# A change to a kernel

A Trainium2 kernel in raw Bass. Each change is traced through the code before it is run; then its result is given, and at the end why.

## The inputs

From the reference program:

~~~python
kernel_name = 'mk_sandwich_d1_jaxref_r8_59b23c'
~~~

The reference program's inputs, by name, type and shape:

~~~text
L0_attn_x: float32 [2, 1024, 128]
L0_attn_Wq: float32 [128, 128]
L0_attn_Wk: float32 [128, 128]
L0_attn_Wv: float32 [128, 128]
L0_attn_Wg: float32 [128, 128]
L0_attn_Wgk1: float32 [128, 16]
L0_attn_Wgk2: float32 [16, 128]
L0_attn_bgk2: float32 [128]
L0_attn_gamma: float32 [128]
L0_attn_beta: float32 [128]
L0_attn_Wout: float32 [128, 128]
L0_ffn_Wqkv: float32 [6, 128, 3072]
L0_ffn_q_scale: float32 [6, 64]
L0_ffn_k_scale: float32 [6, 64]
L0_ffn_Wo: float32 [6, 1024, 128]
L0_ffn_ln_g: float32 [6, 128]
L0_ffn_ln_b: float32 [6, 128]
L0_ffn_W1: float32 [6, 128, 682]
L0_ffn_b1: float32 [6, 682]
L0_ffn_W2: float32 [6, 341, 128]
L0_ffn_b2: float32 [6, 128]
~~~

## The kernel

This version passes the check below. Parts that the changes do not touch are left out, as marked.

~~~python
from contextlib import ExitStack
import concourse.bass as bass
from concourse import mybir
F32 = mybir.dt.float32
BF16 = mybir.dt.bfloat16
F32R = mybir.dt.float32r
I32 = mybir.dt.int32
ALU = mybir.AluOpType
ACT = mybir.ActivationFunctionType
AX_X = mybir.AxisListType.X
P = 128
DIM = 128
BATCH = 2
LENGTH = 1024
POS = LENGTH // P
ROWS = BATCH * POS
GLA_HEADS = 16
GLA_DH = 8
RANK = 16
DEPTH = 6
HEADS = 16
DH = 64
PAIRS = HEADS // 2
INNER = HEADS * DH
HALF = DH // 2
WIN = 32
KEYS = 2 * WIN
HIDDEN = int(DIM * 4 * 2 / 3)
CHUNKS = [(c * P, min(P, HIDDEN - c * P)) for c in range((HIDDEN + P - 1) // P)]
NCH = len(CHUNKS)
QK_SCALE = 8.0
EPS = 1e-5
MASKED = -1e30
TILES = ROWS * DEPTH
BANK = 512
WINDOWS = P // WIN
BLOCKS = 4 * WINDOWS
RSQRT_SEED = 0x5F3759DF
SMALL_LOADED = 16 * (3 + 6 + 2 + 2 * NCH + 1)
def wait(eng, sem, value):
    if not (isinstance(value, int) and value <= 0):
        eng.wait_ge(sem, value)
class Tile:
    def __init__(self, pair, seq):
        self.pair, self.seq = pair, seq
    def lag(self, n):
        d = self.seq - n
        return Tile(self.pair + d // 2, d % 2)
    @property
    def index(self):
        return self.pair * 2 + self.seq
    @property
    def pos(self):
        return self.pair % POS
    @property
    def layer(self):
        return self.pair // POS
    @property
    def live(self):
        return not isinstance(self.pair, int) or 0 <= self.index < TILES
def at(ap, index, size=1):
    return bass.ds(index * size, size)
def build(nc, x, Wq_rep, Wk_rep, Wv, Wg, Wgk1, Wgk2, bgk2, gamma, beta, Wout,
          Wqkv, q_scale, k_scale, Wo, ln_g, ln_b, W1, b1, W2, b2, rope, mask, first, out):
    ctx = ExitStack()
    with ctx:
        def sem(name, stack=ctx):
            return stack.enter_context(nc.semaphore(name))
        def sb(name, shape, dt=F32, stack=ctx):
            return stack.enter_context(nc.sbuf_tensor(name, shape, dt))
        X = sb("X", [P, BATCH, POS, DIM])
# ... lines 72 to 75 left out
        PS = ctx.enter_context(nc.psum_tensor("PS", [P, 8 * BANK], F32))
        def bank(j, n=1):
            return PS[:, j * BANK:(j + n) * BANK]
# ... lines 79 to 87 left out
def phase_one(nc, stack, new_sem, new_sb, bank, env):
    X, X1, ident, minus_half, eps = (env[k] for k in ("X", "X1", "ident", "minus_half", "eps"))
    x_ready, const_ready = env["x_ready"], env["const_ready"]
    def sem(name):
        return new_sem(name, stack)
    def sb(name, shape, dt=F32):
        return new_sb(name, shape, dt, stack)
    T = BATCH * LENGTH
    NB = T // BANK
# ... lines 97 to 119 left out
    rstd = sb("rstd1", [P, ROWS])
    mask_in = sb("mask_in", [P, POS, WINDOWS * KEYS])
    resident = env["resident"]
    loaded = sem("p1_loaded")
# ... lines 124 to 151 left out
    LOOPS = [(b, kk) for kk in range(GLA_DH) for b in range(BATCH)]
    x1f = X1[:, :, :, :].rearrange("p b n d -> p (b n) d")
    xf = X[:, :, :, :].rearrange("p b n d -> p (b n) d")
    with nc.Block() as block:
        @block.sync
        def _(sp):
            for b in range(BATCH):
                sp.dma_start(X1[:, b], env["x"][b].rearrange("(n t) d -> t n d", t=P)).then_inc(x_loaded[b], 16)
            for dst, src in ((wv[:, :], env["Wv"]), (wk[:, :, :], env["Wk_rep"]), (wq[:, :, :], env["Wq_rep"]),
                             (wgk1[:, :], env["Wgk1"]), (wgk2[:, :], env["Wgk2"]),
                             (bgk[:, :], env["bgk2"].rearrange("(p o) -> p o", o=1)),
                             (wg[:, :], env["Wg"]), (wout[:, :], env["Wout"]),
                             (gam[:, :], env["gamma"].rearrange("(p o) -> p o", o=1)),
                             (bet[:, :], env["beta"].rearrange("(p o) -> p o", o=1))):
                sp.dma_start(dst, src).then_inc(loaded, 16)
            resident["load_first"](sp, mask_in)
        ALL_LOADED = 16 * 10
        @block.gpsimd
        def _(pool):
            nc.gpsimd.memset(ident[:, :], 0.0).then_inc(pool_self, 1)
            nc.gpsimd.memset(minus_half[:, :], -0.5).then_inc(const_ready, 1)
            nc.gpsimd.memset(eps[:, :], EPS).then_inc(const_ready, 1)
            pool.wait_ge(pool_self, 1)
            nc.gpsimd.affine_select(out=ident[:, :], in_=ident[:, :], compare_op=ALU.not_equal, fill=1.0,
                                    base=0, pattern=[[-1, P]], channel_multiplier=1).then_inc(const_ready, 1)
            pool.wait_ge(const_ready, 3)
            steps = [1]
            def inverse_deviation(k):
                for b in range(BATCH):
                    s = slice(b * POS, (b + 1) * POS)
                    pool.wait_ge(moments, BATCH * k + b + 1)
                    nc.gpsimd.tensor_tensor(rstd[:, s], mv[:, s, 1], eps[:, s], ALU.add).then_inc(pool_self, 1)
                    steps[0] += 1
                    pool.wait_ge(pool_self, steps[0])
                    nc.gpsimd.tensor_tensor(rstd[:, s], rstd[:, s], minus_half[:, s], ALU.pow).then_inc(rstd_ready, 1)
            inverse_deviation(0)
            nc.gpsimd.tensor_copy(resident["ident16"][:, :], ident[:, :]).then_inc(const_ready, 1)
            nc.gpsimd.memset(resident["qbd"][:, :, :, :, :], 0.0).then_inc(const_ready, 1)
            nc.gpsimd.memset(resident["pT"][:, :, :, :, :], 0.0).then_inc(const_ready, 1)
            pool.wait_ge(resident["small_loaded"], SMALL_LOADED)
            nc.gpsimd.tensor_copy(resident["masks"][:, :, :], mask_in[:, :, :]).then_inc(const_ready, 1)
            for i, (b, kk) in enumerate(LOOPS):
                pool.wait_ge(read_done, i + 1)
                dst = oT[:, b * LENGTH:(b + 1) * LENGTH]
                if kk == 0:
                    nc.gpsimd.tensor_copy(dst, sq[:, i % 2, :]).then_inc(summed, 1)
                else:
                    pool.wait_ge(summed, i - 1)
                    nc.gpsimd.tensor_tensor(dst, dst, sq[:, i % 2, :], ALU.add).then_inc(summed, 1)
            for k in (1, 2, 3):
                inverse_deviation(k)
        @block.tensor
        def _(pe):
            def turn(src, tiles_ready, use, base):
                for j in range(NB):
                    for i in range(4):
                        pe.wait_ge(tiles_ready, base + 4 * j + i + 1)
                        last = nc.tensor.transpose(bank(j)[:, i * P:(i + 1) * P], src(4 * j + i), ident[:, :])
                    last.then_inc(turned, 1)
# ... lines 211 to 303 left out
        def _(dve):
            links = [0]
            def link(ins):
                links[0] += 1
                ins.then_inc(dve_self, 1)
                dve.wait_ge(dve_self, links[0])
            def take_moments(b, src):
                for t in tiles(b):
                    last = nc.vector.bn_stats(stats[:, t, :], src(t))
                link(last)
                for t in tiles(b):
                    last = nc.vector.bn_aggr(mv[:, t, :], stats[:, t, :])
                last.then_inc(moments, 1)
            def tiles(b):
                return range(b * POS, (b + 1) * POS)
            def deviation_ready(k, b):
                dve.wait_ge(rstd_ready, BATCH * k + b + 1)
            def normalise(dst, src, t):
                return nc.vector.tensor_scalar(dst, src, mv[:, t, 0:1], rstd[:, t:t + 1], ALU.subtract, ALU.mult)
            for b in range(BATCH):
                dve.wait_ge(x_loaded[b], 16)
# ... lines 325 to 340 left out
            def key_times_value(i):
                b = LOOPS[i][0]
                dve.wait_ge(krep_done, i + 1)
                nc.vector.tensor_tensor(kv[:, i % 2, :], bank(4 * (i % 2), 2), vT[:, b * LENGTH:(b + 1) * LENGTH],
                                        ALU.mult).then_inc(krep_used, 1)
            key_times_value(0)
            dve.wait_ge(gate_ready, NB)
            for i, (b, kk) in enumerate(LOOPS):
                dve.wait_ge(krep_used, i + 1)
                nc.vector.tensor_tensor_scan(st[:, i % 2, :], gate[:, b * LENGTH:(b + 1) * LENGTH], kv[:, i % 2, :],
                                             0.0, ALU.mult, ALU.add).then_inc(scanned, 1)
                if i + 1 < len(LOOPS):
                    key_times_value(i + 1)
# ... lines 354 to 357 left out
                nc.vector.tensor_tensor(sq[:, i % 2, :], bank(4 * (i % 2) + 2, 2), st[:, i % 2, :],
                                        ALU.mult).then_inc(read_done, 1)
            def o(t):
                return bank(t // 4)[:, (t % 4) * P:(t % 4 + 1) * P]
# ... lines 362 to 369 left out
            for j in range(NB):
                s = slice(j * BANK, (j + 1) * BANK)
                dve.wait_ge(turned_out, NB + j + 1)
                nc.vector.tensor_tensor(xnT[:, s], xnT[:, s], za[:, s], ALU.mult).then_inc(mixed, 1)
            def y(t):
                return bank(4 + t // 4)[:, (t % 4) * P:(t % 4 + 1) * P]
# ... lines 376 to 390 left out
def phase_two_residents(env, sem, sb):
# ... lines 392 to 401 left out
    ropes = sb("ropes", [P, POS, 4 * DH])
    masks = sb("masks", [P, POS, WINDOWS * KEYS], BF16)
    first = sb("first", [P, POS])
    ident16 = sb("ident16", [P, P], BF16)
# ... lines 406 to 411 left out
        def src(w, l):
            return w[l] if isinstance(l, int) else w[bass.ds(l, 1)].squeeze(0)
        def load_wkq(l):
            sp.dma_start(wkq[:, 0:INNER], src(Wqkv, l)[:, INNER:2 * INNER]).then_inc(wkq_in, 16)
            sp.dma_start(wkq[:, INNER:2 * INNER], src(Wqkv, l)[:, 0:INNER]).then_inc(wkq_in, 16)
        def load_wv(l):
            sp.dma_start(wv[:, :], src(Wqkv, l)[:, 2 * INNER:3 * INNER]).then_inc(wv_in, 16)
        def load_wo(l):
            sp.dma_start(wo[:, :, :], src(Wo, l).rearrange("(h p) d -> p h d", p=P)).then_inc(wo_in, 16)
        def load_w1(l):
            sp.dma_start(w1[:, :], src(W1, l)).then_inc(w1_in, 16)
        def load_w2(l):
            whole = HIDDEN // P
            sp.dma_start(w2[:, 0:whole, :],
                         src(W2, l)[0:whole * P, :].rearrange("(c p) d -> p c d", p=P)).then_inc(w2_in, 16)
            sp.dma_start(w2[0:HIDDEN - whole * P, whole, :],
                         src(W2, l)[whole * P:HIDDEN, :]).then_inc(w2_in, 16)
        return load_wkq, load_wv, load_wo, load_w1, load_w2
    def load_first(sp, mask_in):
# ... lines 431 to 433 left out
        def small_load(dst, src):
            small.append(1)
            sp.dma_start(dst, src, allow_slow_non_contiguous=True).then_inc(small_loaded, 16)
# ... lines 437 to 439 left out
        for n, name in ((0, "k_scale"), (2, "q_scale")):
            sc = env[name].rearrange("(o l) e -> o l e", o=1).to_broadcast([P, DEPTH, DH])
            small_load(scales[:, :, n, :], sc)
            small_load(scales[:, :, n + 1, 0:HALF], sc[:, :, HALF:DH])
# ... lines 444 to 446 left out
        for part in range(2):
            for c, (c0, m) in enumerate(CHUNKS):
                o = part * HIDDEN + c0
                small_load(b1_all[0:m, part, c, :], env["b1"][:, o:o + m].rearrange("l d -> d l"))
        small_load(b2_all[:, :, :], env["b2"].rearrange("(o l) d -> o l d", o=1).to_broadcast([P, DEPTH, DIM]))
        assert 16 * len(small) == SMALL_LOADED
    return locals()
def phase_two(nc, stack, new_sem, new_sb, bank, env):
    X, ident, minus_half, eps = (env[k] for k in ("X", "ident", "minus_half", "eps"))
    x_ready = env["x_ready"]
    def sem(name):
        return new_sem(name, stack)
    def sb(name, shape, dt=F32):
        return new_sb(name, shape, dt, stack)
# ... lines 461 to 470 left out
    W_CHUNKS = 3 * INNER // BANK
# ... lines 472 to 483 left out
    vs = [sb(f"vs{b}", [P, INNER]) for b in range(2)]
    mx = sb("mx", [P, BLOCKS])
    ex = sb("ex", [P, BLOCKS, KEYS])
    es = sb("es", [P, BLOCKS])
    er = sb("er", [P, BLOCKS])
    pn = sb("pn", [P, BLOCKS, KEYS])
    warm = sb("warm", [P, 1])
    oT = sb("o_T", [P, PAIRS, P])
    xmid = [sb(f"xmid{b}", [P, DIM]) for b in range(2)]
    xf = [sb(f"xf{b}", [P, P + 1]) for b in range(2)]
    stats = sb("stats2", [P, 6])
    mv = sb("mv2", [P, 2])
    rstd = sb("rstd2", [P, 1])
    vareps = sb("vareps", [P, 1])
    xn = sb("xn2", [P, DIM])
    xnT = sb("xnT2", [P, P])
    ge = sb("ge", [P, NCH, P])
    u = sb("u", [P, NCH, P])
    xm2 = sb("xm2", [P, DIM])
    init = sem("init")
    wkq_in, wv_in, wo_in, w1_in, w2_in = (env["resident"][k + "_in"] for k in ("wkq", "wv", "wo", "w1", "w2"))
    w_rounded, w_split = sem("w_rounded"), sem("w_split")
    x_rounded, x_split = sem("x_rounded"), sem("x_split")
    xcur_ready = sem("xcur_ready")
    rope_ready = sem("rope_ready")
    xp_done = sem("xp_done")
    xs_halo = sem("xs_halo")
    xs_ready = sem("xs_ready")
    k_done, q_done, v_done = sem("k_done"), sem("q_done"), sem("v_done")
    k_sq, q_sq, v_out = sem("k_sq"), sem("q_sq"), sem("v_out")
    k_prod, q_prod = sem("k_prod"), sem("q_prod")
    norm_chain = sem("norm_chain")
    sq_halved = sem("sq_halved")
    norm_ready = sem("norm_ready")
    k_sum, q_sum = sem("k_sum"), sem("q_sum")
    k_hat, q_hat = sem("k_hat"), sem("q_hat")
    k_halo = sem("k_halo")
    tk_done, tq_done, tk_out, tq_out = sem("tk_done"), sem("tq_done"), sem("tk_out"), sem("tq_out")
    s_done = sem("s_done")
    max_ready = sem("max_ready")
    d_ready = sem("d_ready")
    exp_done = sem("exp_done")
    sum_chain = sem("sum_chain")
    p_ready = sem("p_ready")
    pt_done, pt_out = sem("pt_done"), sem("pt_out")
    v_halo = [sem(f"v_halo{b}") for b in range(2)]
    v_shifted = [sem(f"v_shifted{b}") for b in range(2)]
    pv_done, o_out = sem("pv_done"), sem("o_out")
    warmed = sem("warmed")
    wo_done = sem("wo_done")
    xmid_ready = sem("xmid_ready")
    f1_done, xf_halo, xf_ready, f2_done = sem("f1_done"), sem("xf_halo"), sem("xf_ready"), sem("f2_done")
    ln_chain = sem("ln_chain")
    ln_moments = sem("ln_moments")
    eps_added = sem("eps_added")
    rstd_ready = sem("rstd_ready")
    xn_ready = sem("xn_ready")
    f3_done = sem("f3_done")
    xnT_ready = sem("xnT_ready")
    gate_done, up_done = sem("gate_done"), sem("up_done")
    gelu_done = sem("gelu_done")
    u_ready = sem("u_ready")
    y2_done = sem("y2_done")
    bias_added = sem("bias_added")
    TAIL = 4
    HEAD_STEPS = range(-1, 6)
    LOOP_PAIRS = (3, (TILES - 2) // 2)
    TAIL_STEPS = range(2 * LOOP_PAIRS[1], TILES + TAIL)
    def run(engine, step, new_layer=None):
        def both(pair):
            step(Tile(pair, 0))
            step(Tile(pair, 1))
        if new_layer is not None:
            new_layer(0)
        for s in HEAD_STEPS:
            step(Tile(s // 2, s % 2))
        if new_layer is None:
            with engine.Fori(*LOOP_PAIRS) as pair:
                both(pair)
        else:
            with engine.Fori(LOOP_PAIRS[0], POS) as pair:
                both(pair)
            with engine.Fori(1, DEPTH - 1) as l:
                new_layer(l)
                with engine.Fori(0, POS) as n:
                    both(l * POS + n)
            new_layer(DEPTH - 1)
# ... lines 571 to 574 left out
    def weights(chunk):
        w, c = (wkq, chunk) if chunk < 2 * INNER // BANK else (wv, chunk - 2 * INNER // BANK)
        return w[:, c * BANK:(c + 1) * BANK]
    def wide(ap, n=HEADS):
        return ap.unsqueeze(1).to_broadcast([P, n, ap.shape[-1]])
    def col(ap, index):
        return ap[:, index:index + 1] if isinstance(index, int) else ap[:, bass.ds(index, 1)]
    def tile_of(ap, index):
        return ap[:, index, :] if isinstance(index, int) else ap[:, bass.ds(index, 1), :].squeeze(1)
    T_BANKS = {"k": (4, 6), "q": (5, 7)}
    Y2_BANK = 4
    S_BANK = 5
    LN_BANK = 7
    WO_BANK = 4
    GATE_BANK = 4
    with nc.Block() as block:
# ... lines 591 to 593 left out
            def halo(a):
                sp.wait_ge(pv_done, (a.index - 1) * 2)
                sp.dma_start(vs[a.seq][0:WIN, :], vn[a.seq][P - WIN:P, :]).then_inc(v_halo[a.seq], 16)
            def shift(a):
                sp.wait_ge(v_out, (a.index + 1) * 2)
                sp.dma_start(vs[a.seq][WIN:P, :], vn[a.seq][0:P - WIN, :]).then_inc(v_shifted[a.seq], 16)
            def pair_of_tiles(pair):
                for seq in range(2):
                    halo(Tile(pair, seq))
                    shift(Tile(pair, seq))
            for seq in range(2):
                shift(Tile(0, seq))
            with nc.sync.Fori(1, POS - 1) as pair:
                pair_of_tiles(pair)
            with nc.sync.Fori(1, DEPTH) as l:
                pair_before, first_pair, second_pair = l * POS - 1, l * POS, l * POS + 1
                sp.wait_ge(w_split, l * W_CHUNKS)
                load_wkq(l)
                load_wv(l)
                pair_of_tiles(pair_before)
                pair_of_tiles(first_pair)
                sp.wait_ge(wo_done, l * ROWS)
                load_wo(l)
                halo(Tile(second_pair, 0))
                shift(Tile(second_pair, 0))
                sp.wait_ge(gate_done, l * ROWS)
                load_w1(l)
                halo(Tile(second_pair, 1))
                sp.wait_ge(y2_done, l * ROWS)
                load_w2(l)
                shift(Tile(second_pair, 1))
                with nc.sync.Fori(2, POS - 1) as n:
                    pair_of_tiles(first_pair + n)
            pair_of_tiles(TILES // 2 - 1)
        INIT = 10
        @block.gpsimd
        def _(pool):
            for buf in (xs[0], xs[1], xf[0], xf[1]):
                nc.gpsimd.memset(buf[:, P:P + 1], 0.0).then_inc(init, 1)
            for buf in kT:
                nc.gpsimd.memset(buf[:, :, P:P + WIN], 0.0).then_inc(init, 1)
            nc.gpsimd.memset(warm[:, :], 0.0).then_inc(init, 1)
            nc.gpsimd.memset(one[:, :], 1.0).then_inc(init, 1)
            for buf in vs:
                nc.gpsimd.memset(buf[0:WIN, :], 0.0).then_inc(init, 1)
            pool.wait_ge(small_loaded, SMALL_LOADED)
            def inverse_deviation(f):
                pool.wait_ge(ln_moments, f.index + 1)
                nc.gpsimd.tensor_tensor(vareps[:, :], mv[:, 1:2], eps[:, 0:1], ALU.add).then_inc(eps_added, 1)
                pool.wait_ge(eps_added, f.index + 1)
                nc.gpsimd.tensor_tensor(rstd[:, :], vareps[:, :], minus_half[:, 0:1], ALU.pow).then_inc(rstd_ready, 1)
            def step(now):
                nxt, a, f = now.lag(-1), now, now.lag(3)
                if nxt.live:
                    pool.wait_ge(x_ready, nxt.index + 1)
                    wait(pool, xp_done, nxt.index)
                    nc.gpsimd.tensor_copy(xcur[:, :], tile_of(X[:, nxt.seq], nxt.pos)).then_inc(xcur_ready, 1)
                    wait(pool, q_prod, nxt.index - 1)
                    sc = scales[:, :, :, :].rearrange("p l a e -> p l (a e)")
                    nc.gpsimd.tensor_tensor(turn_tab[nxt.seq][:, :, :].rearrange("p a e -> p (a e)"),
                                            tile_of(ropes, nxt.pos), tile_of(sc, nxt.layer),
                                            ALU.mult).then_inc(rope_ready, 1)
                if a.live:
                    k, q = kq[a.seq][:, 0], kq[a.seq][:, 1]
                    pool.wait_ge(k_prod, a.index + 1)
                    nc.gpsimd.tensor_tensor(k, k, kq_sin[:, 0], ALU.add).then_inc(k_sum, 1)
                    for n, square in enumerate((k_sq, q_sq)):
                        pool.wait_ge(square, a.index + 1)
                        part = sqr[:, n * HEADS:(n + 1) * HEADS, :]
                        nc.gpsimd.tensor_tensor(part[:, :, 0:HALF], part[:, :, 0:HALF], part[:, :, HALF:DH],
                                                ALU.add).then_inc(sq_halved, 1)
                    if f.live:
                        inverse_deviation(f)
                if nxt.live:
                    pool.wait_ge(xs_ready, nxt.index + 1)
                    wait(pool, v_done, (nxt.index - 1) * 2)
                    whole = xs[nxt.seq][:, 0:P]
                    nc.gpsimd.tensor_tensor(x_hi[nxt.seq][:, :], whole, one[:, :].to_broadcast([P, P]),
                                            ALU.mult).then_inc(x_rounded, 1)
                    pool.wait_ge(x_rounded, nxt.index + 1)
                    nc.gpsimd.tensor_tensor(x_lo[nxt.seq][:, :], whole, x_hi[nxt.seq][:, :].bitcast(F32),
                                            ALU.subtract).then_inc(x_split, 1)
                if a.live:
                    pool.wait_ge(q_prod, a.index + 1)
                    nc.gpsimd.tensor_tensor(q, q, kq_sin[:, 1], ALU.add).then_inc(q_sum, 1)
                if f.live and not a.live:
                    inverse_deviation(f)
                if a.live:
                    pool.wait_ge(norm_ready, a.index + 1)
                    for n, (summed, hat) in enumerate(((k_sum, k_hat), (q_sum, q_hat))):
                        pool.wait_ge(summed, a.index + 1)
                        for j in range(2):
                            part = kq[a.seq][:, n, 8 * j:8 * j + 8]
                            by = inv[:, n * HEADS + 8 * j:n * HEADS + 8 * j + 8]
                            nc.gpsimd.tensor_tensor(part, part, by.unsqueeze(2).to_broadcast([P, 8, DH]),
                                                    ALU.mult).then_inc(hat, 1)
            run(nc.gpsimd, step)
        @block.tensor
        def _(pe):
            pe.wait_ge(init, INIT)
            pe.wait_ge(small_loaded, SMALL_LOADED)
            def project(a, b, chunk):
                columns = slice(chunk * BANK, (chunk + 1) * BANK)
                hi, lo = x_hi[a.seq][:, :], x_lo[a.seq][:, :]
                nc.tensor.matmul(bank(b), hi, w_hi[:, columns], start=True, stop=False)
                nc.tensor.matmul(bank(b), hi, w_lo[:, columns], start=False, stop=False)
                return nc.tensor.matmul(bank(b), lo, w_hi[:, columns], start=False, stop=True)
            def turn(dst, src):
                return nc.tensor.transpose(dst, src, ident[:, :])
            def step(now):
                nxt, a, t, w, f, g = (now.lag(n) for n in (-1, 0, 1, 2, 3, 4))
                if a.live:
                    pe.wait_ge(x_split, a.index + 1)
                    wait(pe, v_out, a.index * 2)
                    for n, done in enumerate((k_done, q_done)):
                        if n == 1:
                            wait(pe, o_out, (a.index - 1) * 2)
                            if not w.live:
                                wait(pe, q_prod, a.index)
                        pe.wait_ge(w_split, a.layer * W_CHUNKS + 2 * n + 2)
                        for j in (2 * n, 2 * n + 1):
                            last = project(a, j, j)
                        last.then_inc(done, 1)
                if g.live:
                    pe.wait_ge(u_ready, g.index + 1)
                if t.live:
                    for n, (name, ready, done) in enumerate((("k", k_hat, tk_done), ("q", q_hat, tq_done))):
                        for j in range(2):
                            pe.wait_ge(ready, t.index * 2 + j + 1)
                            for i in range(4):
# ... lines 724 to 735 left out
                if f.live or nxt.live:
                    if a.live:
                        pe.wait_ge(k_prod, a.index + 1)
                    elif not nxt.live:
                        pe.wait_ge(v_out, TILES * 2)
                if f.live:
# ... lines 742 to 746 left out
                def shifted_back():
                    pe.wait_ge(xf_ready, f.index + 1)
                    if t.live:
                        pe.wait_ge(tq_out, t.index * 2 + 2)
                    turn(bank(LN_BANK)[:, 0:P], xf[f.seq][:, 0:P]).then_inc(f2_done, 1)
                if t.live:
                    for half in range(2):
                        pe.wait_ge(tq_out, t.index * 2 + half + 1)
                        nc.tensor.matmul(bank(S_BANK + half), ident16[:, :], wide(tile_of(masks, t.pos), 2),
                                         start=True, stop=False, skip_group_check=True)
                        for h2 in range(4 * half, 4 * half + 4):
                            rows = 64 * (h2 % 2)
                            for win in range(WINDOWS):
                                block_at = ((h2 // 2) % 2) * WINDOWS + (win % 2) * 2 + win // 2
                                last = nc.tensor.matmul(
                                    bank(S_BANK + half)[rows:rows + 64, block_at * KEYS:(block_at + 1) * KEYS],
                                    qbd[:, h2, win].rearrange("p a i -> p (a i)"),
                                    kT[t.seq][:, h2, WIN * win:WIN * win + KEYS],
                                    start=False, stop=(win == WINDOWS - 1), skip_group_check=True,
                                    tile_position=(0, rows))
                        last.then_inc(s_done, 1)
                        if half == 0 and f.live:
                            shifted_back()
                if f.live and not t.live:
                    shifted_back()
                if a.live:
                    pe.wait_ge(w_split, (a.layer + 1) * W_CHUNKS)
                    if nxt.live:
                        pe.wait_ge(xs_ready, nxt.index + 1)
                    for half in range(2):
                        project(a, half, 4 + half).then_inc(v_done, 1)
                def normalised_back():
                    pe.wait_ge(xn_ready, f.index + 1)
                    turn(bank(LN_BANK)[:, 0:P], xn[:, :]).then_inc(f3_done, 1)
                if w.live:
                    pe.wait_ge(wo_in, (w.layer + 1) * 16)
                    if not a.live:
                        pe.wait_ge(o_out, w.index * 2 + 2)
                    if g.live:
                        pe.wait_ge(x_ready, g.index + ROWS + 1)
                    for h2 in range(PAIRS):
                        if h2 == PAIRS - 2 and f.live:
                            normalised_back()
                        last = nc.tensor.matmul(bank(WO_BANK)[:, 0:DIM], oT[:, h2, :], wo[:, h2, :],
                                                start=(h2 == 0), stop=(h2 == PAIRS - 1))
                    last.then_inc(wo_done, 1)
                def probabilities(half):
                    pe.wait_ge(p_ready, t.index * 2 + half + 1)
                    for i in range(4):
                        b = 8 * half + 2 * i
                        last = turn(bank(S_BANK + half)[:, i * P:(i + 1) * P],
                                    pn[:, b:b + 2, :].rearrange("p w k -> p (w k)"))
                    last.then_inc(pt_done, 1)
                def feed_forward(part, b, done):
                    for c, (c0, m) in enumerate(CHUNKS):
                        last = nc.tensor.matmul(bank(b)[0:m, c * P:(c + 1) * P],
                                                w1[:, part * HIDDEN + c0:part * HIDDEN + c0 + m], xnT[:, :],
                                                start=True, stop=True)
                    last.then_inc(done, 1)
                if f.live and not w.live:
                    normalised_back()
                if t.live:
                    probabilities(0)
                if f.live:
                    pe.wait_ge(w1_in, (f.layer + 1) * 16)
                    pe.wait_ge(xnT_ready, f.index + 1)
                    feed_forward(0, LN_BANK, up_done)
                    if w.live:
                        pe.wait_ge(xmid_ready, w.index + 1)
                    elif g.live:
                        pe.wait_ge(x_ready, g.index + ROWS + 1)
                    feed_forward(1, GATE_BANK, gate_done)
                if t.live:
                    probabilities(1)
                if t.live:
                    if not a.live:
                        wait(pe, o_out, t.index * 2)
                    pe.wait_ge(v_shifted[t.seq], (t.pair + 1) * 16)
                    for half in range(2):
                        pe.wait_ge(pt_out, t.index * 2 + half + 1)
                        for h in range(8 * half, 8 * half + 8):
                            h2, odd = h // 2, h % 2
                            out = bank(2 + half)[64 * odd:64 * odd + 64, (h2 % 4) * P:(h2 % 4 + 1) * P]
                            out = out.rearrange("p (v w i) -> p v w i", w=2, i=WIN)
                            for parity, values in enumerate((vs[t.seq], vn[t.seq])):
                                last = nc.tensor.matmul(out[:, :, parity, :], values[:, h * DH:(h + 1) * DH],
                                                        pT[:, 2 * (h // 4) + parity, h % 4, :, :],
                                                        start=True, stop=True, skip_group_check=True,
                                                        tile_position=(0, 64 * odd))
                        last.then_inc(pv_done, 1)
            run(nc.tensor, step)
        @block.scalar
        def _(act):
            act.wait_ge(init, INIT)
            act.wait_ge(small_loaded, SMALL_LOADED)
            def shifted(xb, src, halo, ready):
                nc.scalar.activation(xb[0:64, 0:P], src[0:64, :], ACT.Copy)
                nc.scalar.activation(xb[64:P, 1:P + 1], src[64:P, :], ACT.Copy).then_inc(ready, 1)
            def step(now):
                nxt, a, t, f = (now.lag(n) for n in (-1, 0, 1, 3))
                if f.live:
                    xb = xf[f.seq]
                    wait(act, f2_done, f.index - 1)
                    nc.scalar.activation(xb[:, 0:1], xb[:, P:P + 1], ACT.Copy,
                                         scale=col(first, f.pos)).then_inc(xf_halo, 1)
                if nxt.live:
                    xb = xs[nxt.seq]
                    wait(act, v_done, (nxt.index - 1) * 2)
                    nc.scalar.activation(xb[:, 0:1], xb[:, P:P + 1], ACT.Copy,
                                         scale=col(first, nxt.pos)).then_inc(xs_halo, 1)
                if a.live:
                    wait(act, norm_ready, a.index)
                    for n, (done, out) in enumerate(((k_done, k_sq), (q_done, q_sq))):
                        act.wait_ge(done, a.index + 1)
                        nc.scalar.activation(sqr[:, n * HEADS:(n + 1) * HEADS, :].rearrange("p h e -> p (h e)"),
                                             bank(2 * n, 2), ACT.Square).then_inc(out, 1)
                if t.live:
                    act.wait_ge(k_halo, t.index + 1)
                    wait(act, s_done, t.index * 2)
                    for j in range(2):
                        act.wait_ge(tk_done, t.index * 2 + j + 1)
# ... lines 868 to 888 left out
                if t.live:
                    wait(act, warmed, t.index)
                    nc.scalar.activation(warm[:, :], warm[:, :], ACT.Exp, scale=0.0).then_inc(warmed, 1)
                    for half in range(2):
                        act.wait_ge(d_ready, t.index * 2 + half + 1)
                        e = ex[:, 8 * half:8 * half + 8, :]
                        nc.scalar.activation(e, e, ACT.Exp).then_inc(exp_done, 1)
                if a.live:
                    wait(act, v_halo[a.seq], a.pair * 16)
                    for half in range(2):
                        act.wait_ge(v_done, a.index * 2 + half + 1)
                        nc.scalar.activation(vn[a.seq][:, half * BANK:(half + 1) * BANK], bank(half),
                                             ACT.Copy).then_inc(v_out, 1)
                def probabilities(half):
                    act.wait_ge(pt_done, t.index * 2 + half + 1)
                    for wi in range(2):
                        rows = slice(64 * wi, 64 * wi + 64)
                        last = nc.scalar.activation(
                            pT[rows, 4 * half:4 * half + 4, :, wi, :],
                            bank(S_BANK + half)[rows, :].rearrange("p (g h i) -> p g h i", h=4, i=WIN), ACT.Copy)
                    last.then_inc(pt_out, 1)
                if f.live:
                    act.wait_ge(f3_done, f.index + 1)
                    wait(act, gate_done, f.index)
                    nc.scalar.activation(xnT[:, :], bank(LN_BANK)[:, 0:P], ACT.Identity,
                                         scale=col(g_all, f.layer), bias=col(b_all, f.layer)).then_inc(xnT_ready, 1)
                if t.live:
                    wait(act, pv_done, t.index * 2)
                    probabilities(0)
                if t.live:
                    probabilities(1)
                if f.live:
                    act.wait_ge(gate_done, f.index + 1)
                    wait(act, u_ready, f.index)
                    for c, (c0, m) in enumerate(CHUNKS):
                        last = nc.scalar.activation(ge[0:m, c, :], bank(GATE_BANK)[0:m, c * P:(c + 1) * P], ACT.Gelu,
                                                    bias=col(b1_all[0:m, 1, c, :], f.layer))
                    last.then_inc(gelu_done, 1)
                if t.live:
                    wait(act, wo_done, t.index)
                    for half in range(2):
                        act.wait_ge(pv_done, t.index * 2 + half + 1)
                        nc.scalar.activation(oT[:, 4 * half:4 * half + 4, :].rearrange("p h t -> p (h t)"),
                                             bank(2 + half), ACT.Copy).then_inc(o_out, 1)
            def round_weights(l):
                for chunk in range(W_CHUNKS):
                    if chunk == 0:
                        act.wait_ge(wkq_in, (l + 1) * 32)
                        wait(act, q_done, l * ROWS)
                    if chunk == 4:
                        act.wait_ge(wv_in, (l + 1) * 16)
                        wait(act, v_done, l * (2 * ROWS))
                    nc.scalar.activation(w_hi[:, chunk * BANK:(chunk + 1) * BANK], weights(chunk),
                                         ACT.Copy).then_inc(w_rounded, 1)
            run(nc.scalar, step, round_weights)
        @block.vector
        def _(dve):
            dve.wait_ge(init, INIT)
            dve.wait_ge(small_loaded, SMALL_LOADED)
            NORM_LINKS = 12
            def step(now):
                nxt, a, t, w, f, g = (now.lag(n) for n in (-1, 0, 1, 2, 3, 4))
                if g.live:
                    dve.wait_ge(gelu_done, g.index + 1)
                    dve.wait_ge(up_done, g.index + 1)
                    wait(dve, y2_done, g.index)
                    for c, (c0, m) in enumerate(CHUNKS):
                        last = nc.vector.scalar_tensor_tensor(u[0:m, c, :], bank(LN_BANK)[0:m, c * P:(c + 1) * P],
                                                              col(b1_all[0:m, 0, c, :], g.layer), ge[0:m, c, :],
                                                              ALU.add, ALU.mult)
                    last.then_inc(u_ready, 1)
                if a.live:
                    dve.wait_ge(rope_ready, a.index + 1)
                    wait(dve, tq_done, (a.index - 1) * 2)
                def products(n, square, done):
                    dve.wait_ge(square, a.index + 1)
                    wait(dve, (k_sum, q_sum)[n], a.index)
                    src = bank(2 * n, 2).rearrange("p (h e) -> p h e", e=DH)
                    cos, sin = turn_tab[a.seq][:, 2 * n, :], turn_tab[a.seq][:, 2 * n + 1, :]
                    nc.vector.tensor_tensor(kq[a.seq][:, n], src, wide(cos), ALU.mult)
                    nc.vector.tensor_tensor(kq_sin[:, n, :, 0:HALF], src[:, :, HALF:DH], wide(sin[:, 0:HALF]), ALU.mult)
                    nc.vector.tensor_tensor(kq_sin[:, n, :, HALF:DH], src[:, :, 0:HALF], wide(sin[:, HALF:DH]),
                                            ALU.mult).then_inc(done, 1)
                if a.live:
                    products(0, k_sq, k_prod)
                if a.live:
                    products(1, q_sq, q_prod)
                if g.live:
                    dve.wait_ge(bias_added, g.index + 1)
                    dve.wait_ge(y2_done, g.index + 1)
                    nc.vector.tensor_tensor(tile_of(X[:, g.seq], g.pos), bank(Y2_BANK)[:, 0:DIM], xm2[:, :],
                                            ALU.add).then_inc(x_ready, 1)
                def blocks(half, buf):
                    return buf[:, 8 * half:8 * half + 8]
                def over_keys(half, buf):
                    return blocks(half, buf).unsqueeze(2).to_broadcast([P, 8, KEYS])
                def statistics():
                    dve.wait_ge(f2_done, f.index + 1)
                    nc.vector.bn_stats(stats[:, :], bank(LN_BANK)[:, 0:DIM]).then_inc(ln_chain, 1)
                if t.live:
                    for half in range(2):
                        if half == 1 and f.live:
                            dve.wait_ge(ln_chain, f.index + 1)
                        dve.wait_ge(s_done, t.index * 2 + half + 1)
                        scores = bank(S_BANK + half).rearrange("p (b k) -> p b k", k=KEYS)
                        nc.vector.tensor_reduce(blocks(half, mx), scores, AX_X, ALU.max).then_inc(max_ready, 1)
                        if half == 1 and f.live:
                            nc.vector.bn_aggr(mv[:, :], stats[:, :]).then_inc(ln_moments, 1)
                        dve.wait_ge(max_ready, t.index * 2 + half + 1)
                        nc.vector.tensor_tensor(ex[:, 8 * half:8 * half + 8, :], scores, over_keys(half, mx),
                                                ALU.subtract).then_inc(d_ready, 1)
                        if half == 0 and f.live:
                            statistics()
                if f.live and not t.live:
                    statistics()
                    dve.wait_ge(ln_chain, f.index + 1)
                    nc.vector.bn_aggr(mv[:, :], stats[:, :]).then_inc(ln_moments, 1)
                def probabilities(half):
                    dve.wait_ge(sum_chain, t.index * 4 + 2 * half + 1)
                    nc.vector.reciprocal(blocks(half, er), blocks(half, es)).then_inc(sum_chain, 1)
                    dve.wait_ge(sum_chain, t.index * 4 + 2 * half + 2)
                    wait(dve, pt_done, t.index * 2)
                    nc.vector.tensor_tensor(pn[:, 8 * half:8 * half + 8, :], ex[:, 8 * half:8 * half + 8, :],
                                            over_keys(half, er), ALU.mult).then_inc(p_ready, 1)
                def sums(half):
                    dve.wait_ge(exp_done, t.index * 2 + half + 1)
                    nc.vector.tensor_reduce(blocks(half, es), ex[:, 8 * half:8 * half + 8, :], AX_X,
                                            ALU.add).then_inc(sum_chain, 1)
                if t.live:
                    sums(0)
                if f.live:
                    dve.wait_ge(rstd_ready, f.index + 1)
                    wait(dve, f3_done, f.index)
                    nc.vector.tensor_scalar(xn[:, :], bank(LN_BANK)[:, 0:DIM], mv[:, 0:1], rstd[:, 0:1],
                                            ALU.subtract, ALU.mult).then_inc(xn_ready, 1)
                if t.live:
                    probabilities(0)
                if t.live:
                    sums(1)
                if w.live:
                    dve.wait_ge(wo_done, w.index + 1)
                    wait(dve, f1_done, w.index - 1)
                    nc.vector.tensor_tensor(xmid[w.seq][:, :], bank(WO_BANK)[:, 0:DIM], tile_of(X[:, w.seq], w.pos),
                                            ALU.add).then_inc(xmid_ready, 1)
                if t.live:
                    probabilities(1)
                def add_bias():
                    nc.vector.tensor_tensor(xm2[:, :], xmid[f.seq][:, :], tile_of(b2_all, f.layer),
                                            ALU.add).then_inc(bias_added, 1)
                def keep_window():
                    wait(dve, s_done, (nxt.index - 1) * 2)
                    wait(dve, tk_out, (nxt.index - 1) * 2)
                    nc.vector.tensor_scalar(kT[nxt.seq][:, :, 0:WIN], kT[nxt.seq][:, :, P:P + WIN],
                                            col(first, nxt.pos), None, ALU.mult).then_inc(k_halo, 1)
                between = ([keep_window] if nxt.live else []) + ([add_bias] if f.live else [])
                if not a.live:
                    for other in between:
                        other()
                if a.live:
                    count = [0]
                    def link(ins):
                        count[0] += 1
                        ins.then_inc(norm_chain, 1)
                        if between:
                            between.pop(0)()
                        dve.wait_ge(norm_chain, a.index * NORM_LINKS + count[0])
                    wait(dve, q_hat, a.index * 2)
                    dve.wait_ge(sq_halved, (a.index + 1) * 2)
                    link(nc.vector.tensor_reduce(ss[:, :], sqr[:, :, 0:HALF], AX_X, ALU.add))
                    link(nc.vector.tensor_scalar(ss[:, :], ss[:, :], 1e-24, None, ALU.max))
                    link(nc.vector.tensor_scalar(seed[:, :], ss[:, :].bitcast(I32), 1, None, ALU.logical_shift_right))
                    link(nc.vector.tensor_scalar(inv[:, :].bitcast(I32), seed[:, :], -1.0, float(RSQRT_SEED),
                                                 ALU.mult, ALU.add))
                    for n in range(3):
                        link(nc.vector.tensor_tensor(tmp[:, :], inv[:, :], inv[:, :], ALU.mult))
                        link(nc.vector.scalar_tensor_tensor(tmp[:, :], tmp[:, :], -0.5, ss[:, :], ALU.mult, ALU.mult))
                        ins = nc.vector.scalar_tensor_tensor(inv[:, :], tmp[:, :], 1.5, inv[:, :], ALU.add, ALU.mult)
                        if n < 2:
                            link(ins)
                    ins.then_inc(norm_ready, 1)
                    assert count[0] == NORM_LINKS
            def rest_of_weights(l):
                wait(dve, v_done, l * (2 * ROWS))
                for chunk in range(W_CHUNKS):
                    s = slice(chunk * BANK, (chunk + 1) * BANK)
                    dve.wait_ge(w_rounded, l * W_CHUNKS + chunk + 1)
                    nc.vector.tensor_tensor(w_lo[:, s], weights(chunk), w_hi[:, s].bitcast(F32),
                                            ALU.subtract).then_inc(w_split, 1)
            run(nc.vector, step, rest_of_weights)
def phase_three(nc, stack, new_sem, new_sb, env):
    X, X1, minus_half, eps = (env[k] for k in ("X", "X1", "minus_half", "eps"))
    def sem(name):
        return new_sem(name, stack)
# ... lines 1082 to 1089 left out
    QUARTER = ROWS // 4
    with nc.Block() as block:
        @block.gpsimd
        def _(pool):
            pool.wait_ge(moments, 1)
            nc.gpsimd.tensor_tensor(rstd[:, :], mv[:, :, 1], eps[:, :], ALU.add).then_inc(eps_added, 1)
            pool.wait_ge(eps_added, 1)
            nc.gpsimd.tensor_tensor(rstd[:, :], rstd[:, :], minus_half[:, :], ALU.pow).then_inc(rstd_ready, 1)
        @block.vector
        def _(dve):
# ... lines 1100 to 1108 left out
            for t in range(ROWS):
                nc.vector.tensor_scalar(z[:, t, :], xf[:, t, :], mv[:, t, 0:1], rstd[:, t:t + 1],
                                        ALU.subtract, ALU.mult).then_inc(normed, 1)
            for q in range(4):
                s = slice(q * QUARTER, (q + 1) * QUARTER)
# ... lines 1114 to 1116 left out
        def _(sp):
            dst = env["out"].rearrange("b (n t) d -> t (b n) d", t=P)
            for q in range(4):
                s = slice(q * QUARTER, (q + 1) * QUARTER)
                sp.wait_ge(summed, q + 1)
                sp.dma_start(dst[:, s, :], z[:, s, :]).then_inc(stored, 16)
            sp.wait_ge(stored, 64)
def shape_constants():
    import numpy as np
    f = np.float32
    half = np.arange(0, DH, 2, dtype=f)
# ... lines 1128 to 1134 left out
    def both(lo, hi):
        return np.concatenate([lo, hi], -1)
# ... lines 1137 to 1139 left out
    i = np.arange(WIN)[:, None] + WIN
    j = np.arange(KEYS)[None, :]
    later = np.where((i < j) | (i > j + WIN), MASKED, 0.0)
    start = np.where(j < WIN, MASKED, later)
    rows0 = np.tile(np.concatenate([start, later, later, later], 1), (4, 1))
    rows = np.tile(np.concatenate([later] * WINDOWS, 1), (4, 1))
# ... lines 1146 to 1149 left out
def kernel(**inputs):
# ... lines 1151 to 1153 left out
    def gla(name):
        return np.ascontiguousarray(inputs["L0_attn_" + name])
    def ffn(name):
        return np.ascontiguousarray(inputs["L0_ffn_" + name])
    def repeated(w):
        w = w.reshape(DIM, GLA_HEADS, GLA_DH).transpose(0, 2, 1)
        return np.ascontiguousarray(np.repeat(w, GLA_DH, axis=2))
# ... lines 1161 to 1168 left out
    aps = {name: nc.dram_tensor("in_" + name, a.shape, mybir.dt.from_np(a.dtype), kind="ExternalInput").ap()
           for name, a in arrays.items()}
    out = nc.dram_tensor("out", (BATCH, LENGTH, DIM), F32, kind="ExternalOutput").ap()
# ... lines 1172 to 1175 left out
~~~

## The check

Each version is built for the chip and then run in the instruction-level simulator with its race detector on. The run must end, and the outputs must be finite and agree with the reference within bounds. A version can fail by a data race, a semaphore race, a deadlock, NaN or inf, wrong values, a read of memory that it has not written, or a refusal by the build. The simulator fills memory that was never written with NaN and refuses most reads of bytes that still belong to an earlier tile. The race detector takes semaphore waits and drains, with what follows from them, as order. Queue order serves between TensorE's matmuls and transposes, except in the row-tile case below; on another engine it does not order a compute instruction's write after an earlier compute instruction's read, whatever the distance. It also counts as data races, when nothing orders them, two engines on one PSUM bank and 32-partition quadrant, reads included; two matmuls from different row tiles of one tiling mode into one bank and quadrant; and two Pool instructions in which different Q7 cores both read or both write the same 16 partitions, the cores being counted from each operand's start partition. A wait on an engine's compute instruction covers its earlier compute instructions. Most reads of SBUF or PSUM bytes last written under another tensor's name are refused, padding included.

## Change 1, to the kernel above

~~~diff
--- before.py
+++ after.py
@@ -524,7 +524,7 @@
     d_ready = sem("d_ready")
     exp_done = sem("exp_done")
     sum_chain = sem("sum_chain")
-    p_ready = sem("p_ready")
+    p_ready = [sem(f"p_ready{half}") for half in range(2)]
     pt_done, pt_out = sem("pt_done"), sem("pt_out")
     v_halo = [sem(f"v_halo{b}") for b in range(2)]
     v_shifted = [sem(f"v_shifted{b}") for b in range(2)]
@@ -643,7 +643,7 @@
                 pool.wait_ge(eps_added, f.index + 1)
                 nc.gpsimd.tensor_tensor(rstd[:, :], vareps[:, :], minus_half[:, 0:1], ALU.pow).then_inc(rstd_ready, 1)
             def step(now):
-                nxt, a, f = now.lag(-1), now, now.lag(3)
+                nxt, a, t, f = (now.lag(n) for n in (-1, 0, 1, 3))
                 if nxt.live:
                     pool.wait_ge(x_ready, nxt.index + 1)
                     wait(pool, xp_done, nxt.index)
@@ -664,6 +664,8 @@
                                                 ALU.add).then_inc(sq_halved, 1)
                     if f.live:
                         inverse_deviation(f)
+                if f.live and not a.live:
+                    inverse_deviation(f)
                 if nxt.live:
                     pool.wait_ge(xs_ready, nxt.index + 1)
                     wait(pool, v_done, (nxt.index - 1) * 2)
@@ -673,11 +675,15 @@
                     pool.wait_ge(x_rounded, nxt.index + 1)
                     nc.gpsimd.tensor_tensor(x_lo[nxt.seq][:, :], whole, x_hi[nxt.seq][:, :].bitcast(F32),
                                             ALU.subtract).then_inc(x_split, 1)
+                if t.live:
+                    pool.wait_ge(sum_chain, t.index * 4 + 2)
+                    wait(pool, pt_done, t.index * 2)
+                    nc.gpsimd.tensor_tensor(pn[:, 0:8, :], ex[:, 0:8, :],
+                                            er[:, 0:8].unsqueeze(2).to_broadcast([P, 8, KEYS]),
+                                            ALU.mult).then_inc(p_ready[0], 1)
                 if a.live:
                     pool.wait_ge(q_prod, a.index + 1)
                     nc.gpsimd.tensor_tensor(q, q, kq_sin[:, 1], ALU.add).then_inc(q_sum, 1)
-                if f.live and not a.live:
-                    inverse_deviation(f)
                 if a.live:
                     pool.wait_ge(norm_ready, a.index + 1)
                     for n, (summed, hat) in enumerate(((k_sum, k_hat), (q_sum, q_hat))):
@@ -791,7 +797,7 @@
                                                 start=(h2 == 0), stop=(h2 == PAIRS - 1))
                     last.then_inc(wo_done, 1)
                 def probabilities(half):
-                    pe.wait_ge(p_ready, t.index * 2 + half + 1)
+                    pe.wait_ge(p_ready[half], t.index + 1)
                     for i in range(4):
                         b = 8 * half + 2 * i
                         last = turn(bank(S_BANK + half)[:, i * P:(i + 1) * P],
@@ -995,6 +1001,8 @@
                         if half == 1 and f.live:
                             nc.vector.bn_aggr(mv[:, :], stats[:, :]).then_inc(ln_moments, 1)
                         dve.wait_ge(max_ready, t.index * 2 + half + 1)
+                        if half == 0:
+                            wait(dve, p_ready[0], t.index)
                         nc.vector.tensor_tensor(ex[:, 8 * half:8 * half + 8, :], scores, over_keys(half, mx),
                                                 ALU.subtract).then_inc(d_ready, 1)
                         if half == 0 and f.live:
@@ -1006,10 +1014,12 @@
                 def probabilities(half):
                     dve.wait_ge(sum_chain, t.index * 4 + 2 * half + 1)
                     nc.vector.reciprocal(blocks(half, er), blocks(half, es)).then_inc(sum_chain, 1)
+                    if half == 0:
+                        return
                     dve.wait_ge(sum_chain, t.index * 4 + 2 * half + 2)
                     wait(dve, pt_done, t.index * 2)
                     nc.vector.tensor_tensor(pn[:, 8 * half:8 * half + 8, :], ex[:, 8 * half:8 * half + 8, :],
-                                            over_keys(half, er), ALU.mult).then_inc(p_ready, 1)
+                                            over_keys(half, er), ALU.mult).then_inc(p_ready[1], 1)
                 def sums(half):
                     dve.wait_ge(exp_done, t.index * 2 + half + 1)
                     nc.vector.tensor_reduce(blocks(half, es), ex[:, 8 * half:8 * half + 8, :], AX_X,
~~~

### Trace

1. The hunks in order.
 - `p_ready` becomes two semaphores, `p_ready0` and `p_ready1`.
 - The Pool `step` gains `t = now.lag(1)`.
 - `inverse_deviation(f)` for `f.live and not a.live` moves ahead of the `nxt` split block.
 - Pool gains a block: waits on `sum_chain` and `pt_done`, then `pn[:, 0:8] = ex[:, 0:8] * er[:, 0:8]`, incrementing `p_ready[0]`.
 - PE `probabilities(half)` waits `p_ready[half]` for `t.index + 1`.
 - DVE waits `p_ready[0] >= t.index` before the half 0 subtract into `ex`.
 - DVE `probabilities(0)` returns after the reciprocal; half 1 increments `p_ready[1]`.

2. Semaphore counts. Before, `p_ready` rose twice per tile. Now Pool raises `p_ready[0]` once per live t and DVE raises `p_ready[1]` once per live t. Tile 0: PE waits for 1 and 1. Tile 40: 41 and 41. Tile 95: 96 and 96. TILES = 16 * 6 = 96, and the head steps -1..5, loop pairs 3..46 and tail steps 94..99 give t every index 0..95 once. Each semaphore has one incrementing engine, so no wait can be met by a foreign increment. Had one semaphore remained, Pool and DVE increments would have been mixed; the split avoids that.

3. `sum_chain` for tile t: `sums(0)` gives 4t+1, reciprocal half 0 gives 4t+2, `sums(1)` 4t+3, reciprocal half 1 4t+4. Pool waits 4t+2: tile 0 waits 2, tile 40 waits 162, tile 95 waits 382. Could `sums(1)` supply the 4t+2 before reciprocal 0 is complete, now that the DVE self wait between them is gone? All increments come from VectorE, whose queue the Trainium skill, on PSUM, describes as strict FIFO, and the check states that a wait on an engine's compute instruction covers its earlier compute instructions. The count 4t+2 therefore means the reciprocal.

4. Data reaching the new Pool multiply. `er[:, 0:8]` comes from the reciprocal at 4t+2. `ex[:, 0:8]` was last written by the ACT Exp; `sums(0)` waited `exp_done >= 2t+1` before reading it, and its increment precedes 4t+2. Both reads are ordered by `pool.wait_ge(sum_chain, t.index * 4 + 2)`.

5. Overwrites of what Pool reads. The next subtract into `ex[:, 0:8]` is on DVE for tile t+1, behind `wait(dve, p_ready[0], t.index)`; for tile 1 that asks for 1, raised by Pool's multiply of tile 0. For tile 0 the helper skips the wait, and nothing has read yet. ACT's in-place Exp follows `d_ready`, incremented by that subtract, so it inherits the order. The next reciprocal into `er[:, 0:8]` comes later in the same DVE step than the `p_ready[0]` wait. Both write-after-read pairs are closed by that one added wait.

6. `pn[:, 0:8]`. Pool writes it for tile t after `pt_done >= 2t`, which is PE's two transpose groups for all tiles up to t-1. The previous Pool write of these bytes precedes PE's read through `p_ready[0]`. DVE writes only `pn[:, 8:16]`, keeping its own `pt_done` wait. The halves are disjoint and PE reads `b = 8 * half + 2 * i` for i 0..3, so rows 0..7 and 8..15 respectively.

7. PSUM bank 5 is the less obvious place. PE's half 0 transposes write `bank(S_BANK)`, which DVE's reduce and subtract have read. The old DVE-issued `p_ready` ordered this directly. Is the order lost when the signal comes from Pool? Pool's wait at 4t+2 covers the subtract, an earlier DVE instruction, and PE then waits on Pool's increment. The chain subtract → reciprocal → Pool multiply → PE transpose holds. Half 1, bank 6, still gets a direct DVE increment.

8. Waits removed from DVE in half 0: `sum_chain >= 4t+2` and `pt_done >= 2t`. What leaned on them? Next on DVE is `sums(1)`, writing `es[:, 8:16]`, disjoint from the reciprocal's `es[:, 0:8]`. Its earlier reader, the half 1 reciprocal of t-1 at count 4t, is covered by the wait for 4t+1 at the start of `probabilities(0)`. `xmid` waits on `wo_done` and `f1_done`. Overwriting `es[:, 0:8]` in tile t+1 follows DVE's waits for 4t+3 and 4t+4 in `probabilities(1)`, which cover reciprocal 0. The read of `mv` and `rstd` by the `xn` instruction is covered by the same waits. Nothing is uncovered.

9. Deadlock in a middle trip, step s = 40: a = 40, t = 39, f = 37. Pool reaches the new wait, 158, after `inverse_deviation(37)`, `xs_ready` for 41 and `v_done >= 80`. DVE reaches reciprocal 0 of tile 39 after products 40 (needs `k_sum`, `q_sum` at 40, both raised in Pool step 39), `p_ready[0] >= 39` (Pool step 39), and `rstd_ready >= 38`, which Pool has given ahead of the new wait. The `q_sum` and hats of tile 40, now behind the multiply, are consumed by DVE and PE in step 41, and the step 40 norm chain needs from Pool only `sq_halved`, raised earlier, and `q_hat >= 80`, from step 39. No cycle there.

10. PE side, same step. PE needs `p_ready[0] >= 40` after the scores, the v projections and `normalised_back`. Pool's path to it needs `xs_ready` for 41, produced by ACT from PE work on `nxt`, and PE issues the v projections after its own `xs_ready` wait too, before `probabilities`. `pt_done >= 78` belongs to step 39. The omitted lines 724 to 735, 742 to 746 and 868 to 888 hide some of these waits; printed consumers show no reverse dependence.

11. Tail, step 96: a dead, t = 95, f = 93. DVE's `xn` needs `rstd_ready >= 94` before reciprocal 0. Had `inverse_deviation` stayed below the new block, Pool would have waited on `sum_chain` 382 while DVE waited on Pool. The moved lines close this. Its `ln_moments >= 94` comes from DVE's half 1 `bn_aggr`, ahead of `xn`. At steps 97 to 98, t is dead and the move changes nothing. In the head, `f.live and not a.live` is never true, so it does not run twice.

12. Step 0: t dead, block skipped. Step 1: t = 0, f dead; Pool waits `sum_chain` 2, DVE gets there with no rstd wait. Closed.

13. Legality. `ex`, `er`, `pn` are fp32 SBUF tensors starting at partition 0; the Trainium skill, on the GPSIMD engine, bars PSUM, and each core stays on its own 16 partitions, so neighbouring Pool instructions share none across cores. The broadcast of `er` has the same form as the existing `by`. Space is unchanged, one semaphore more; the printed ones are well below 256.

14. Weighing: no fault found. The riskiest new access is Pool's read of `ex[:, 0:8]` against DVE's next subtract, closed by `wait(dve, p_ready[0], t.index)`; the riskiest ordering is the tail, closed by the moved `inverse_deviation`. Remaining doubt rests on the lines left out. The forecast is that the version will pass.

Verdict before the run: it passes the check (chance of passing: 91 in 100).

### Result

The version passed the check.

## Why change 1 passed

A near version deadlocked:

~~~text
DeadlockException: Deadlock detected!
simulate(): machine quiescent with 23 timeline(s) still parked — deadlock:
  Core 0: DVE waits for PL, PL waits for DVE.
  The program has branches, so an instruction said to be still to come may never run.
  Core 0: DVE is stuck at I-6142 (EventSemaphore, just before kernel.py:1032): rstd_ready (Sem193) is 93 and must be >= 94. PL I-1477 (TensorTensor, kernel.py:644) would add 1, but comes 3 instructions after I-1472, where PL is stuck; 2 more instructions would add to it.
[cut]
~~~

From that version to this one:

~~~diff
--- before.py
+++ after.py
@@ -665,4 +665,6 @@
                     if f.live:
                         inverse_deviation(f)
+                if f.live and not a.live:
+                    inverse_deviation(f)
                 if nxt.live:
                     pool.wait_ge(xs_ready, nxt.index + 1)
@@ -683,6 +685,4 @@
                     pool.wait_ge(q_prod, a.index + 1)
                     nc.gpsimd.tensor_tensor(q, q, kq_sin[:, 1], ALU.add).then_inc(q_sum, 1)
-                if f.live and not a.live:
-                    inverse_deviation(f)
                 if a.live:
                     pool.wait_ge(norm_ready, a.index + 1)
~~~

The easiest place to break was step 96, where a is dead, t = 95 and f = 93. On VectorE, the `xn` instruction sits behind `dve.wait_ge(rstd_ready, f.index + 1)`, which asks for 94. It precedes the half 0 reciprocal that raises `sum_chain` to 4 * 95 + 2 = 382. Pool's new block waits for that 382. So Pool must issue `inverse_deviation(93)` before the block, and the relocated `if f.live and not a.live:` does so.

The near version kept that call below the block. Its message shows DVE stuck with `rstd_ready` at 93 and needing 94, while the Pool TensorTensor I-1477 that would add 1 comes after I-1472, where Pool is stuck. I-1472 is likely the `sum_chain` wait, since the message does not name it. While a is live, the call inside `if a.live:` already precedes the block, so the head and loop are safe either way.

The deciding rule comes from the code and the message: one engine's instructions issue in program order, so a signal placed behind a wait cannot release that wait.

The data side holds too. `wait(dve, p_ready[0], t.index)` keeps the next subtract off `ex[:, 0:8]` until Pool has read it, and Pool's `pt_done` wait protects `pn[:, 0:8]`.

On a chip. No chip run of this version is shown, and a pass in the simulator leaves that open.

The trace in hindsight. The forecast was right. Step 11 decided it: it took step 96, paired `sum_chain` 382 with `rstd_ready` 94, and named the moved lines as what breaks the cycle. The near version's message shows the `rstd_ready` side of that cycle, with DVE and Pool waiting for each other; it does not name Pool's wait. Recounted, 4 * 95 + 2 = 382 and 93 + 1 = 94; step 9's 158, 80 and 38 also hold. Step 10 rested partly on left-out lines (how `xs_ready` is produced, and PE's omitted waits); the pass settles that no deadlock hides there. It also settles, for the checker, the `ex`, `er` and `pn` orders of steps 4 to 6 and the bank 5 chain of step 7.

To carry over. When a wait for another engine's late result is added to an engine's step, check that every signal the other engine needs first is issued ahead of it, including in tail steps where a conditional such as `not a.live` takes another path.
